# A change to a kernel

A Trainium2 kernel in Tile for eight cores. Each change is traced through the code before it is run; then its result is given, and at the end why.

## The reference

~~~python
import numpy as np
import jax
import jax.numpy as jnp
def _softmax(x, axis=-1):
    return jax.nn.softmax(x, axis=axis)
def _gelu(x):
    return jax.nn.gelu(x, approximate=True)
def _silu(x):
    return jax.nn.silu(x)
def _sigmoid(x):
    return jax.nn.sigmoid(x)
def _layernorm(x, axis=-1, eps=1e-05):
    m = jnp.mean(x, axis=axis, keepdims=True)
    v = jnp.var(x, axis=axis, keepdims=True)
    return (x - m) / jnp.sqrt(v + eps)
def _scatter_add(tgt, idx, src, axis=0):
    return tgt.at[idx].add(src)
def _segment_sum(src, seg, n):
    return jax.ops.segment_sum(src, seg, n)
kernel_name = 'mk_seq_postln_d1_jaxref_r4_f37549'
def setup_float32(seed: int=0):
    np.random.seed(seed)
    _w = jnp.asarray
    def _L0_attn_setup():
        import jax, jax.numpy as jnp
        import numpy as np
        B, T, H, DK, DV = (4, 512, 256, 256, 256)
        key = jax.random.key(0)
        ks = jax.random.split(key, 9)
        s = lambda fan_in: 1.0 / np.sqrt(fan_in)
        return {'y_all': jax.random.normal(ks[0], (B, T, H), dtype=jnp.float32), 'Wq': jax.random.uniform(ks[1], (H, DK), jnp.float32, -s(H), s(H)), 'bq': jax.random.uniform(ks[2], (DK,), jnp.float32, -s(H), s(H)), 'Wk': jax.random.uniform(ks[3], (H, DK), jnp.float32, -s(H), s(H)), 'bk': jax.random.uniform(ks[4], (DK,), jnp.float32, -s(H), s(H)), 'Wv': jax.random.uniform(ks[5], (H, DV), jnp.float32, -s(H), s(H)), 'bv': jax.random.uniform(ks[6], (DV,), jnp.float32, -s(H), s(H)), 'Wo': jax.random.uniform(ks[7], (DV, H), jnp.float32, -s(DV), s(DV)), 'bo': jax.random.uniform(ks[8], (H,), jnp.float32, -s(DV), s(DV))}
    _L0_attn_in = _L0_attn_setup()
    def _L0_ffn_setup():
        import jax, jax.numpy as jnp
        import numpy as np
        BLOCK = 16
        _GRID = jnp.array([0.0, 0.5, 1.0, 1.5, 2.0, 3.0, 4.0, 6.0], dtype=jnp.float32)
        _MID = jnp.array([0.25, 0.75, 1.25, 1.75, 2.5, 3.5, 5.0], dtype=jnp.float32)
        def fp4_quant_dequant(x):
            shape = x.shape
            xb = x.reshape(shape[:-1] + (shape[-1] // BLOCK, BLOCK))
            scale = jnp.max(jnp.abs(xb), axis=-1, keepdims=True) / 6.0
            scale = jnp.maximum(scale, jnp.float32(1e-12))
            xn = xb / scale
            idx = jnp.searchsorted(_MID, jnp.abs(xn))
            q = _GRID[idx] * jnp.sign(xn) * scale
            return q.reshape(shape)
        def fp4_linear(x, w):
            xq = fp4_quant_dequant(x)
            wq = fp4_quant_dequant(w)
            return jnp.einsum('bsk,nk->bsn', xq, wq)
        key = jax.random.key(0)
        k1, k2, k3, k4 = jax.random.split(key, 4)
        H, I = (256, 704)
        x = jax.random.normal(k1, (4, 1024, H), dtype=jnp.float32)
        w_gate = jax.random.normal(k2, (I, H), dtype=jnp.float32) * 0.02
        w_up = jax.random.normal(k3, (I, H), dtype=jnp.float32) * 0.02
        w_down = jax.random.normal(k4, (H, I), dtype=jnp.float32) * 0.02
        return {'x': x, 'w_gate': w_gate, 'w_up': w_up, 'w_down': w_down}
    _L0_ffn_in = _L0_ffn_setup()
    _d = {'L0_attn_y_all': _L0_attn_in['y_all'], 'L0_attn_Wq': _L0_attn_in['Wq'], 'L0_attn_bq': _L0_attn_in['bq'], 'L0_attn_Wk': _L0_attn_in['Wk'], 'L0_attn_bk': _L0_attn_in['bk'], 'L0_attn_Wv': _L0_attn_in['Wv'], 'L0_attn_bv': _L0_attn_in['bv'], 'L0_attn_Wo': _L0_attn_in['Wo'], 'L0_attn_bo': _L0_attn_in['bo'], 'L0_ffn_w_gate': _L0_ffn_in['w_gate'], 'L0_ffn_w_up': _L0_ffn_in['w_up'], 'L0_ffn_w_down': _L0_ffn_in['w_down']}
    _x0 = _d['L0_attn_y_all']
    _d['L0_attn_y_all'] = jax.random.normal(jax.random.fold_in(jax.random.key(0), 1), (8, 2048, 256), dtype=_x0.dtype)
    del _x0
    return _d
def reference_float32(L0_attn_y_all, L0_attn_Wq, L0_attn_bq, L0_attn_Wk, L0_attn_bk, L0_attn_Wv, L0_attn_bv, L0_attn_Wo, L0_attn_bo, L0_ffn_w_gate, L0_ffn_w_up, L0_ffn_w_down):
    def _L0_attn_ref(y_all, Wq, bq, Wk, bk, Wv, bv, Wo, bo):
        import jax, jax.numpy as jnp
        import numpy as np
        B, T, H, DK, DV = (4, 512, 256, 256, 256)
        dk = Wq.shape[1]
        q = (y_all @ Wq + bq) / jnp.sqrt(jnp.asarray(dk, y_all.dtype))
        k = y_all @ Wk + bk
        v = y_all @ Wv + bv
        scores = jnp.einsum('bqd,bkd->bqk', q, k)
        t = y_all.shape[1]
        causal = jnp.tril(jnp.ones((t, t), dtype=bool))
        scores = jnp.where(causal[None], scores, jnp.asarray(-jnp.inf, scores.dtype))
        w = jax.nn.softmax(scores, axis=-1)
        ctx = jnp.einsum('bqk,bkd->bqd', w, v)
        return ctx @ Wo + bo
    def _L0_ffn_ref(x, w_gate, w_up, w_down):
        import jax, jax.numpy as jnp
        import numpy as np
        BLOCK = 16
        _GRID = jnp.array([0.0, 0.5, 1.0, 1.5, 2.0, 3.0, 4.0, 6.0], dtype=jnp.float32)
        _MID = jnp.array([0.25, 0.75, 1.25, 1.75, 2.5, 3.5, 5.0], dtype=jnp.float32)
        def fp4_quant_dequant(x):
            shape = x.shape
            xb = x.reshape(shape[:-1] + (shape[-1] // BLOCK, BLOCK))
            scale = jnp.max(jnp.abs(xb), axis=-1, keepdims=True) / 6.0
            scale = jnp.maximum(scale, jnp.float32(1e-12))
            xn = xb / scale
            idx = jnp.searchsorted(_MID, jnp.abs(xn))
            q = _GRID[idx] * jnp.sign(xn) * scale
            return q.reshape(shape)
        def fp4_linear(x, w):
            xq = fp4_quant_dequant(x)
            wq = fp4_quant_dequant(w)
            return jnp.einsum('bsk,nk->bsn', xq, wq)
        gate = fp4_linear(x, w_gate)
        y = fp4_linear(x, w_up)
        h = jax.nn.silu(gate) * y
        return fp4_linear(h, w_down)
    x = L0_attn_y_all
    x = _layernorm(x + _L0_attn_ref(x, L0_attn_Wq, L0_attn_bq, L0_attn_Wk, L0_attn_bk, L0_attn_Wv, L0_attn_bv, L0_attn_Wo, L0_attn_bo), axis=-1)
    x = _layernorm(x + _L0_ffn_ref(x, L0_ffn_w_gate, L0_ffn_w_up, L0_ffn_w_down), axis=-1)
    return x
_drawn_inputs = setup_float32
def setup_float32(seed=0):
    import zlib
    import numpy as np
    out = dict(_drawn_inputs(seed))
    spreads = {}
    factors = {'L0_attn_Wq': 5.852,
     'L0_attn_bq': 8.0,
     'L0_attn_Wk': 5.786,
     'L0_attn_bk': 64.0,
     'L0_attn_bv': 2.707}
    for name, (base, spread) in spreads.items():
        noise = np.random.default_rng([zlib.crc32(name.encode()), seed]).standard_normal(out[name].shape)
        drawn = base * np.exp(spread * noise) if base else spread * noise
        out[name] = jnp.asarray(drawn.astype(out[name].dtype))
    for name, factor in factors.items():
        out[name] = (out[name] * factor).astype(out[name].dtype)
    return out
def setup_inputs():
    return {k: jnp.asarray(v).astype(jnp.bfloat16) for k, v in setup_float32(0).items()}
def reference(**inputs):
    out = reference_float32(**{k: v.astype(jnp.float32) for k, v in inputs.items()})
    return jax.tree.map(lambda v: v.astype(jnp.bfloat16), out)
~~~

## The kernel

This version passes the check below.

~~~python
from concourse import mybir
import concourse.bass as bass
from concourse.libnrt import PhysicalAddress, get_dma_mask_from_physical, logical_to_physical_core_id
from concourse.masks import make_identity
A = mybir.AluOpType
AF = mybir.ActivationFunctionType
AX = mybir.AxisListType
BF = mybir.dt.bfloat16
F32 = mybir.dt.float32
F16 = mybir.dt.float16
U16 = mybir.dt.uint16
PSUM = bass.MemoryType.PSUM
P = 128
T = 2048
H = 256
I = 704
NT = T // P
CH = 512
NCH = T // CH
MAGIC = 1.5 * 2.0**32
SHIFT = -30.0
RMIN, RMAX = 1e-34, 2.5e31
S14 = 2.0**14
GROUP = [list(range(8))]
class Buf:
    def __init__(self, pool, shape, dtype, tag):
        self.pool, self.shape, self.dtype, self.tag = pool, shape, dtype, tag
        self.tile = None
    @property
    def t(self):
        if self.tile is None:
            self.tile = self.pool.tile(self.shape, self.dtype, name="ps_" + self.tag, tag=self.tag)
        return self.tile
class Plan:
    def __init__(self):
        self.ops, self.task = [], None
    def op(self, alts, r=(), w=(), tab=None, ready=0):
        self.ops.append(dict(alts=alts, r=list(r), w=list(w), tab=tab, ready=ready, task=self.task))
        return len(self.ops) - 1
    def emit(self, order):
        for x in order.split() if order else map(str, range(len(self.ops))):
            i, _, a = x.partition(".")
            self.ops[int(i)]["alts"][int(a or 0)][2]()
ORDER = """
0 2 1 3 8 10 9 12 6 11 4 7 18 5.1 39 13 19.1 37 40 16 24 14 38 22 17 15.1 138 20 41 21.1 23 30 49 47 31 42.1 25 139 136 50 26 43 55 27 33 44 56 51 34
45 48 28 35 230 52 228 229 36 32 146 137 29 46 231.1 57 76 82 77 74 68 53 83 54.1 75 117 84 111 69 85 61 78 112 92 58 113 86 79 140 93 118 87 80 94.1
114 119.1 88.1 70 95.2 62 59 141 72 96 60 142 71 97 115 144 120.2 73 234 121 143 81 89.2 63 174 235 90 65.1 158 116 64 91 145 98.1 181 99 159 122 147
182 175 208 183 123 176 100 124 177 201 102 170 101 154 171 103 202 184 160 203 104.1 204.1 205.2 164 66 178.1 67 125 185 126 167 173 179 162 127 172
105 148 180 332 165 186 232 187 149 155 128 166 206 156 188 129 233.1 168 163 189 152 333 246 157 106.1 169 130 190 238 247 207 209 239 161 150 107
192 210 267 211.1 212.2 191 248 268 213 214 193 250 249 269 262 108.1 153 270 151 252 215 131 216 264 242 263 194.1 253 217 254 271 236 219 218 303
237 243 244 220 255 251 265 304 132 221.1 222 305 195 272 133.1 258 196.1 306 109 307.1 245 240 273 197 256 308.2 223 241 260 257 198.1 311 110.1 224
261 312 225 309 259 313 411 266 314 406 315.1 316.2 412 317 407 408 310 414.1 318 432 413 409.1 410.2 134 434 433 415.2 135 437 319 416 320 438 435
466 439 440.1 436.1 321 462 417 441.2 322 487 418 464 493 442 323 461 419.1 467 463 324 226 468 199 469 274 443 465 325.1 227 444 470.1 488 490 326
495 492 275 420 489 327 421 471 282 494 276 200 445 283 277 491.1 328 284 278 472 496 521 285 473 547 286 523 279.1 446 516 497 287.1 517 422 522 519
518 474 329 524 288 336 280 423 337 475 447 525 424 281 498 549 548 520 289 573 499 550 542 476.1 290.1 338 291 500 544 526 543 575 551.1 339 450 545
425 501 527 546.1 340 292 528 569 294 426 599 529.1 502.1 571 330 293 427 568 552 477 341 345 331 295 428 429 570 346 553 530 478 296.1 347 554 430
297 342.1 348 431 555 595 601 349 572.1 298 594 350 343 503 596 299 351.1 574 344 597 556 479 300.1 600 576 598.1 352 334 602 577 353 448 504 578
354.1 505 355 301 449 367 335 531 368 302 579 356 603 369 357 580 604 358 370 581.1 376 371 359 372 377 605 557.1 378 360.1 582 373.1 379 361 606 451
362.1 380 374 381 398 607 628 452 624 382.1 630 608 629 626 399 583 453 623 375 400 363 631 401 654 454.1 383 625 534 632 402 650 656 384 403 627 649
404 385.1 652 364.1 455 655 405 633 651 679 386 657 586 506 681 456.1 634 653.1 658 457 387 635 532 388 507 458 480 659 533 609 678 389 508 481 683
509.1 680 660 684 482 636 685 510 558 483.1 459 686 661 365 484 511.1 559 709 390 687.1 612 535 711 637 759 512 391 485 662 682.1 584 486 536 705 392
585 710 513 663 393 610 460 664 366 707 514 688 560 561 712 537 638.1 587 611 713.1 538.1 562 394 704 563 760 689 539 564.1 639 588 706 690 565 613
640 515 540.1 589 708.1 691 733 541 590.1 614 738 591 566.1 735 615 641 714 642 567 616 617 740 592.1 734 692 395 593 715 667 618.1 761 716 619 739
643 736 842.1 838.1 840.1 839.1 843.1 841.1 837.1 836.1 717 665 620 741.1 763 762 644 737 693 666 621 742.2 396 766 718 764 767 743 768 668 769 645
765.1 719.1 397 694 744 669 722 770.1 796 745 695 795 670 746 696 671 798 820 646 771 797 819 672 822 790 747 821 647 791 772 673.1 792 799.1 773 720
793 774 697 721 622 794.1 823 775 824 648 748.1 776 723 674 698 800 826 825 749 724 827 675 751 699 779 750 725 777 828 700 676 726 801 829 727 778
752 701 728.1 802 729 780 702 753 830.1 703 803 754 730 804 755.1 781 731 677 756 782 805.1 783 853 784 757.1 831 806 758 785.1 808 786 807.1 832 787
809 788 833 732 834 835 848 810 844 846 845 811 812.1 847.1 849 813 850 814.1 815 789 851 816 852 817 854 855 856 857 858 818 860 859 861
"""
def input_shard_spec():
    return {"L0_attn_y_all": (("core_a", "core_b", "hbm"), None, None)}
def kernel(tc, ins, outs):
    nc = tc.nc
    v, act, pool, pe, sp = nc.vector, nc.scalar, nc.gpsimd, nc.tensor, nc.sync
    y_in = ins["L0_attn_y_all"]
    out = outs[0]
    from contextlib import ExitStack
    with ExitStack() as es:
        cp = es.enter_context(tc.tile_pool(name="const", bufs=1))
        wk = cp
        ps_p = es.enter_context(tc.tile_pool(name="ps_p", bufs=8, space=PSUM))
        wq = cp.tile([P, 2, H], BF, name="wq")
        wkk = cp.tile([P, 2, H], BF, name="wkk")
        wv = cp.tile([P, 2, H], BF, name="wv")
        wo = cp.tile([P, 2, H], BF, name="wo")
        xs = [cp.tile([P, 4, H], BF, name=f"x{c}") for c in range(NCH)]
        xd = y_in[0].rearrange("(t p) h -> p t h", p=P)
        bq = cp.tile([P, 2], BF, name="bq")
        bv = cp.tile([P, 2], BF, name="bv")
        bo = cp.tile([1, H], BF, name="bo")
        sp.dma_start(out=wkk[:], in_=ins["L0_attn_Wk"][:, :].rearrange("(k p) d -> p k d", p=P))
        act.dma_start(out=wq[:], in_=ins["L0_attn_Wq"][:, :].rearrange("(k p) d -> p k d", p=P))
        sp.dma_start(out=xs[0][:], in_=xd[:, 0:4, :])
        with nc.allow_non_contiguous_dma(reason="tiny bias vectors"):
            act.dma_start(out=bq[:], in_=ins["L0_attn_bq"][:].rearrange("(k p) -> p k", p=P))
        act.dma_start(out=wv[:], in_=ins["L0_attn_Wv"][:, :].rearrange("(k p) d -> p k d", p=P))
        sp.dma_start(out=wo[:], in_=ins["L0_attn_Wo"][:, :].rearrange("(k p) d -> p k d", p=P))
        sp.dma_start(out=xs[1][:], in_=xd[:, 4:8, :])
        with nc.allow_non_contiguous_dma(reason="tiny bias vectors"):
            sp.dma_start(out=bv[:], in_=ins["L0_attn_bv"][:].rearrange("(k p) -> p k", p=P))
        sp.dma_start(out=bo[:], in_=ins["L0_attn_bo"][:].rearrange("(o h) -> o h", o=1))
        sp.dma_start(out=xs[2][:], in_=xd[:, 8:12, :])
        sp.dma_start(out=xs[3][:], in_=xd[:, 12:16, :])
        warm = cp.tile([P, CH], BF, name="warm")
        v.memset(warm[:], 0.0)
        ident = cp.tile([P, P], BF, name="ident")
        make_identity(nc, ident[:])
        ones1 = cp.tile([1, P], BF, name="ones1")
        v.memset(ones1[:], 1.0)
        nhalf = cp.tile([P, 16], F32, name="nhalf")
        v.memset(nhalf[:], -0.5)
        epst = cp.tile([P, 1], F32, name="epst")
        v.memset(epst[:], 1e-5)
        sqd = cp.tile([P, 1], F32, name="sqd")
        pw = ps_p.tile([P, CH], F32, name="ps_p", tag="p")
        for i in range(5):
            pe.matmul(pw[:], lhsT=warm[:, 0:P], rhs=warm[:], start=True, stop=True)
        pid = pool.partition_id()
        wgu = cp.tile([88, 2, H], BF, name="wgu")
        wd = cp.tile([32, I], BF, name="wd")
        for g, nm in enumerate(("L0_ffn_w_gate", "L0_ffn_w_up")):
            src = ins[nm][:, :].rearrange("(b w) h -> w b h", w=16)
            for q in range(2):
                pool.dma_start(out=wgu[44 * q : 44 * q + 44, g, :], in_=src[bass.ds(pid * 2 + q, 1), :, :])
        srcd = ins["L0_ffn_w_down"][:, :].rearrange("(b w) i -> w b i", w=16)
        for q in range(2):
            pool.dma_start(out=wd[16 * q : 16 * q + 16, :], in_=srcd[bass.ds(pid * 2 + q, 1), :, :])
        plan = [Plan()]
        def op(*args, **kw):
            return plan[0].op(*args, **kw)
        def task(*name):
            plan[0].task = name
        def bank(shape, dt=F32):
            return Buf(ps_p, shape, dt, "p")
        def flat(ap):
            return ap.rearrange("p a b -> p (a b)")
        def evac(o, i, n, r, w):
            return op([("ACT", 52 + 0.833 * n, lambda: act.copy(o(), i())), ("DVE", 65 + 0.52 * n, lambda: v.tensor_copy(o(), i()))], r=r, w=w)
        def transpose4(w, wname, rdy):
            ps = bank([P, 4, P], BF)
            def f():
                for k in range(2):
                    for c in range(2):
                        pe.transpose(ps.t[:, c * 2 + k, :], w[:, k, c * P : (c + 1) * P], ident[:])
            r = cp.tile([P, 2, H], BF, name=wname)
            op([("PE", 4 * 66, f)], w=[ps], ready=rdy)
            evac(lambda: flat(r[:]), lambda: flat(ps.t[:]), 512, [ps], [wname])
            return r
        def product(lT, lk, r, name, scale, rdy=0):
            o = cp.tile([P, 2, H], BF, name=name)
            for m in range(2):
                ps = bank([P, H])
                def f(m=m, ps=ps):
                    for k in range(2):
                        pe.matmul(ps.t[:], lhsT=lT[:, k, m * P : (m + 1) * P], rhs=r[:, k, :], start=k == 0, stop=k == 1)
                op([("PE", 265, f)], r=lk, w=[ps], ready=rdy)
                op([("DVE", 331, lambda m=m, ps=ps: v.tensor_scalar(o[:, m, :], ps.t[:], scale, 0.0, op0=A.mult, op1=A.add)), ("ACT", 270, lambda m=m, ps=ps: act.mul(o[:, m, :], ps.t[:], scale))], r=[ps], w=[(name, m)])
            return o
        xT = [cp.tile([P, 2, CH], BF, name=f"xT{c}") for c in range(NCH)]
        qT = [cp.tile([P, 2, CH], BF, name=f"qT{c}") for c in range(NCH)]
        V = [cp.tile([P, 2, H + 1], BF, name=f"V{c}") for c in range(NT // 2)]
        X_AT = [3700, 5350, 6350, 7150]
        def make_xT(c):
            task("xT", c)
            for k in range(2):
                ps = bank([P, 4, P], BF)
                def f(k=k, ps=ps):
                    for a in range(4):
                        pe.transpose(ps.t[:, a, :], xs[c][:, a, k * P : (k + 1) * P], ident[:])
                op([("PE", 264, f)], w=[ps], ready=X_AT[c])
                evac(lambda k=k: xT[c][:, k, :], lambda ps=ps: flat(ps.t[:]), 512, [ps], [("xT", c, k)])
        def make_qT(c):
            task("qT", c)
            for m in range(2):
                ps = bank([P, CH])
                def f(m=m, ps=ps):
                    for k in range(2):
                        pe.matmul(ps.t[:], lhsT=M[:, k, m * P : (m + 1) * P], rhs=xT[c][:, k, :], start=k == 0, stop=k == 1)
                op([("PE", 525, f)], r=[("M", 0), ("M", 1), ("xT", c, 0), ("xT", c, 1)], w=[ps])
                op(
                    [
                        ("ACT", 571, lambda m=m, ps=ps: act.activation(qT[c][:, m, :], ps.t[:], AF.Identity, bias=cq[:, m : m + 1])),
                        ("DVE", 658, lambda m=m, ps=ps: v.tensor_scalar(qT[c][:, m, :], ps.t[:], cq[:, m : m + 1], 0.0, op0=A.add, op1=A.add)),
                    ],
                    r=[ps, "cq"],
                    w=[("qT", c, m)],
                )
        def make_V(c):
            task("V", c)
            ps = bank([P, 2, H])
            xc = 2 * c // 4
            def f():
                for a in range(2):
                    t = 2 * c + a
                    for k in range(2):
                        pe.matmul(ps.t[:, a, :], lhsT=xT[xc][:, k, (t % 4) * P : (t % 4 + 1) * P], rhs=wvo[:, k, :], start=k == 0, stop=k == 1)
            op([("PE", 530, f)], r=[("wvo", 0), ("wvo", 1), ("xT", xc, 0), ("xT", xc, 1)], w=[ps])
            op([("DVE", 598, lambda: v.tensor_tensor(V[c][:, :, 0:H], ps.t[:], cvec[:].unsqueeze(1).to_broadcast([P, 2, H]), op=A.add))], r=[ps, "cvec"], w=[("V", c)])
        for c in range(NT // 2):
            pool.memset(V[c][:, :, H : H + 1], 1.0)
        task("M")
        wkT = transpose4(wkk, "wkT", 2500)
        wqT = transpose4(wq, "wqT", 2950)
        M = product(wqT, ["wqT", "wkT"], wkT, "M", 1.0 / 16.0)
        cq = cp.tile([P, 2], F32, name="cq")
        psb = bank([P, 2])
        def f():
            for m in range(2):
                for k in range(2):
                    pe.matmul(psb.t[:, m : m + 1], lhsT=wkT[:, k, m * P : (m + 1) * P], rhs=bq[:, k : k + 1], start=k == 0, stop=k == 1)
        make_xT(0)
        task("cq")
        op([("PE", 100, f)], r=["wkT"], w=[psb], ready=3850)
        op([("DVE", 67, lambda: v.tensor_scalar(cq[:], psb.t[:], 1.0 / 16.0, 0.0, op0=A.mult, op1=A.add))], r=[psb], w=["cq"])
        make_qT(0)
        task("wvo")
        wvT = transpose4(wv, "wvT", 4600)
        wvo = product(wvT, ["wvT"], wo, "wvo", 1.0, 4200)
        bvr = cp.tile([P, 2, P], BF, name="bvr")
        cvec = cp.tile([P, H], F32, name="cvec")
        op([("DVE", 202, lambda: v.tensor_copy(bvr[:], bv[:].unsqueeze(2).to_broadcast([P, 2, P])))], w=["bvr"], ready=5500)
        psc = bank([P, H])
        def f():
            for k in range(2):
                pe.matmul(psc.t[:], lhsT=bvr[:, k, :], rhs=wo[:, k, :], start=k == 0, stop=False)
            pe.matmul(psc.t[:], lhsT=ones1[:], rhs=bo[:], start=False, stop=True)
        op([("PE", 500, f)], r=["bvr"], w=[psc], ready=5600)
        op([("DVE", 331, lambda: v.tensor_copy(cvec[:], psc.t[:]))], r=[psc], w=["cvec"])
        mine = cp.tile([P, 544], BF, name="mine")
        wall = cp.tile([P, 8, 544], BF, name="wall")
        every = cp.tile([P, 8, NT, H], BF, name="every")
        PIECES = [(0, 2), (2, 2), (4, 4), (8, 2), (10, 2), (12, 2), (14, 1), (15, 1)]
        flg = cp.tile([P, 2], F32, name="flg")
        flgs = cp.tile([P, 8, 2], F32, name="flgs")
        cc = es.enter_context(tc.collective(replica_groups=GROUP, shared_outs=[wall[:], every[:], flgs[:]], sems=6 + len(PIECES)))
        pool.memset(mine[64:128, 352 + 160 : 544], 0.0)
        def quant_rows(w, np_, ng, nb, name):
            gb = nb // ng
            n = nb * 16
            am = cp.tile([np_, nb], F32, name=name + "am")
            s = cp.tile([np_, nb], F32, name=name + "s")
            r = cp.tile([np_, nb], F32, name=name + "r")
            q = cp.tile([np_, n], F16, name=name + "q")
            o = cp.tile([np_, n], BF, name=name + "o")
            def wmaj(t):
                return t[:].rearrange("p (g w b) -> p g w b", w=16, g=ng)
            def bc(t):
                return t[:].rearrange("p (g b) -> p g b", g=ng).unsqueeze(2).to_broadcast([np_, ng, 16, gb])
            op([("DVE", n * 1.05 + 65, lambda: v.tensor_reduce(am[:], w.rearrange("p (b w) -> p b w", w=16), axis=AX.X, op=A.max, apply_absolute_value=True))], w=[name], ready=7700)
            op([("DVE", 80, lambda: v.tensor_scalar(s[:], am[:], S14 / 6.0, S14 * 1e-12, op0=A.mult, op1=A.max))], r=[name], w=[name])
            op([("DVE", 8 * nb, lambda: v.reciprocal(r[:], s[:]))], r=[name], w=[name])
            op([("DVE", n * 1.05 + 65, lambda: v.tensor_tensor(wmaj(q), w.rearrange("p (g b w) -> p g w b", w=16, g=ng), bc(r), op=A.mult))], r=[name], w=[name])
            op([("DVE", n * 0.27 + 65, lambda: v.tensor_scalar(q[:].bitcast(U16), q[:].bitcast(U16), MAGIC, MAGIC, op0=A.add, op1=A.subtract))], r=[name], w=[name])
            op([("Pool", n * 1.885 + 142, lambda: pool.tensor_tensor(wmaj(o), wmaj(q), bc(s), op=A.mult)), ("DVE", n * 1.05 + 65, lambda: v.tensor_tensor(wmaj(o), wmaj(q), bc(s), op=A.mult))], r=[name], w=[(name, 0), (name, 1)])
            return o
        def ffn_weights():
            task("W")
            wguq = quant_rows(wgu[:].rearrange("p g h -> p (g h)"), 88, 2, 32, "wgu")
            wdq = quant_rows(wd[:], 32, 1, 44, "wd")
            psg = bank([P, 4, 88], BF)
            def f():
                for g in range(2):
                    for k in range(2):
                        pe.transpose(psg.t[:, 2 * g + k, :], wguq[:, g * H + k * P : g * H + (k + 1) * P], ident[0:88, 0:88])
            op([("PE", 264, f)], r=[("wgu", 0), ("wgu", 1)], w=[psg])
            evac(lambda: mine[:, 0:352], lambda: flat(psg.t[:]), 352, [psg], ["mine0"])
            psd = bank([P, 6, 32], BF)
            def f():
                for j in range(6):
                    n = min(P, I - j * P)
                    pe.transpose(psd.t[0:n, j, :], wdq[:, j * P : j * P + n], ident[0:32, 0:32])
            op([("PE", 200, f)], r=[("wd", 0)], w=[psd])
            evac(lambda: mine[:, 352 : 352 + 160], lambda: flat(psd.t[:, 0:5, :]), 160, [psd], ["mine1"])
            evac(lambda: mine[0:64, 352 + 160 : 544], lambda: psd.t[0:64, 5, :], 32, [psd], ["mine2"])
            def f():
                inc = cc.remote_dma_broadcast_einops(wall[:], mine[:], remote_sem=cc.sems[0], repeat="R p f -> S p R f")
                cc.wait_inc(cc.sems[0], inc, acquire=[wall[:]])
            op([("Pool", 60, f)], r=["mine0", "mine1", "mine2"], w=["gather"])
            op([("NET", 9500, lambda: None)], r=["gather"], w=["wall"])
        x1 = [cp.tile([P, 2, H], BF, name=f"x1{c}") for c in range(NT // 2)]
        xqT = [cp.tile([P, 2, 2 * P], BF, name=f"xqT{c}") for c in range(NT // 2)]
        def ring(n, shape, dt, name):
            return [cp.tile(shape, dt, name=f"{name}{i}") for i in range(n)]
        PTw = [5376, 7424]
        PTt = [cp.tile([P, PTw[i]], BF, name=f"PT{i}") for i in range(2)]
        width = [[CH - max(i - 4 * j, 0) * P for i in range(4 * j + 4)] for j in range(NCH)]
        offs = [[sum(width[j][:i]) - (CH - width[j][i]) for i in range(4 * j + 4)] for j in range(NCH)]
        shift = cp.tile([P, 1], F32, name="shift")
        v.memset(shift[:], SHIFT)
        def scores(j):
            nk = 4 * j + 4
            PT = PTt[j % 2]
            groups = [(i,) for i in range(4 * j + 2)] + [(4 * j + 2, 4 * j + 3)]
            for gr in groups:
                i0 = gr[0]
                ps = bank([P, CH])
                u = sum(width[j][i] for i in gr)
                task("S", j, i0)
                lo = offs[j][i0] + CH - width[j][i0]
                def f(gr=gr, ps=ps):
                    uu = 0
                    for i in gr:
                        w = width[j][i]
                        for k in range(2):
                            pe.matmul(ps.t[:, uu : uu + w], lhsT=xT[i // 4][:, k, (i % 4) * P : (i % 4 + 1) * P], rhs=qT[j][:, k, CH - w : CH], start=k == 0, stop=k == 1)
                        uu += w
                rd = [("qT", j, 0), ("qT", j, 1), ("xT", i0 // 4, 0), ("xT", i0 // 4, 1)]
                op([("PE", 2 * u / 1.95, f)], r=rd, w=[ps])
                cols = [("PT", j % 2, z) for z in range(lo // P, (lo + u) // P)]
                op([("ACT", u * 0.833 + 140, lambda ps=ps, lo=lo, u=u: act.activation(PT[:, lo : lo + u], ps.t[:, 0:u], AF.Exp, bias=shift[:, 0:1]))], r=[ps], w=cols, tab="exp")
                for i in gr:
                    if i >= 4 * j:
                        l2 = offs[j][i] + CH - width[j][i]
                        op([("Pool", 238, lambda l2=l2: pool.affine_select(out=PT[:, l2 : l2 + P], in_=PT[:, l2 : l2 + P], pattern=[[1, P]], compare_op=A.is_ge, fill=0.0, base=0, channel_multiplier=-1))], w=[("PT", j % 2, l2 // P)])
        NG = 3
        r1r = ring(NG, [P, 2, H], F32, "r1")
        xqr = ring(NG, [P, 2, H], F16, "xq")
        xor = ring(NG, [P, 2, H], BF, "xo")
        tiny = {}
        def small(shape, dt, name):
            if name not in tiny:
                tiny[name] = cp.tile(shape, dt, name=name)
            return tiny[name]
        rl = cp.tile([P, NT], F32, name="rl")
        def pv(j):
            for d0 in range(0, 4, 2):
                pv_pair(j, d0)
        def pv_pair(j, d0, lhs=None):
            task("pv", j, d0)
            PT = PTt[j % 2]
            c = 2 * j + d0 // 2
            g = c % NG
            r1, q, xo = r1r[g], xqr[g], xor[g]
            mv = small([P, 2, 2], F32, f"mv{g}")
            st = small([P, 2, 6], F32, f"st{g}")
            for a in range(2):
                d = d0 + a
                t = 4 * j + d
                if lhs:
                    safe_probs(t)
                po = bank([P, H + 1])
                for b0 in range(0, t + 1, 4):
                    bl = list(range(b0, min(b0 + 4, t + 1)))
                    def f(bl=bl, po=po, d=d, t=t):
                        for i in bl:
                            lo = offs[j][i] + d * P
                            pe.matmul(po.t[:], lhsT=lhs(i) if lhs else PT[:, lo : lo + P], rhs=V[i // 2][:, i % 2, :], start=i == 0, stop=i == t)
                    rd = [("PT", j % 2, (offs[j][i] + d * P) // P) for i in bl] + [("V", i // 2) for i in bl]
                    op([("PE", 132 * len(bl), f)], r=rd, w=[po])
                op([("DVE", 75, lambda t=t, po=po: v.reciprocal(rl[:, t : t + 1], po.t[:, H : H + 1]))], r=[po], w=[("rl", t)])
                stt = lambda a=a, po=po, d=d, t=t: v.scalar_tensor_tensor(r1[:, a, :], po.t[:, 0:H], rl[:, t : t + 1], xs[j][:, d, :], op0=A.mult, op1=A.add)
                if lhs:
                    op([("DVE", 396, stt)])
                else:
                    op([("ACT", 358, lambda a=a, po=po, t=t: act.mul(r1[:, a, :], po.t[:, 0:H], rl[:, t : t + 1])), ("NONE", 0, lambda: None)], r=[po, ("rl", t)], w=[("r1", g, a)])
                    op(
                        [(e, ns, lambda a=a, d=d, eng=eng: eng.tensor_tensor(r1[:, a, :], r1[:, a, :], xs[j][:, d, :], op=A.add)) for e, ns, eng in (("DVE", 335, v), ("Pool", 623, pool))] + [("DVE", 396, stt)],
                        r=[po, ("rl", t), ("r1", g, a)],
                        w=[("r1", g, a)],
                    )
                op([("DVE", 335, lambda a=a: v.bn_stats(st[:, a, :], r1[:, a, :]))], r=[("r1", g, a)], w=[("st", g, a)])
                op([("DVE", 75, lambda a=a: v.bn_aggr(mv[:, a, :], st[:, a, :]))], r=[("st", g, a)], w=[("mv", g, a)])
            ve = small([P, 2], F32, f"ve{g}")
            rs = small([P, 2], F32, f"rs{g}")
            nm = small([P, 2], F32, f"nm{g}")
            mk = [("mv", g, 0), ("mv", g, 1)]
            op([(e, ns, lambda eng=eng: eng.tensor_scalar(ve[:], mv[:, :, 1], 1e-5, 0.0, op0=A.add, op1=A.add)) for e, ns, eng in (("DVE", 69, v), ("Pool", 175, pool))], r=mk, w=[("ve", g)])
            op([("Pool", 664, lambda: pool.tensor_tensor(rs[:], ve[:], nhalf[:, 0:2], op=A.pow))], r=[("ve", g)], w=[("rs", g)])
            op([("DVE", 70, lambda: v.scalar_tensor_tensor(nm[:], mv[:, :, 0], -1.0, rs[:], op0=A.mult, op1=A.mult))], r=[("rs", g)] + mk, w=[("nm", g)])
            for a in range(2):
                op([("ACT", 493, lambda a=a: act.activation(x1[c][:, a, :].rearrange("p (w b) -> p w b", w=16), r1[:, a, :].rearrange("p (b w) -> p w b", w=16), AF.Identity, bias=nm[:, a : a + 1], scale=rs[:, a : a + 1]))], r=[("r1", g, a), ("nm", g), ("rs", g)], w=[("x1", c, a)])
            am = small([P, 2, 16], F32, f"am{g}")
            s = small([P, 2, 16], BF, f"s{g}")
            r = small([P, 2, 16], BF, f"r{g}")
            xx = x1[c][:].rearrange("p t (w b) -> p t w b", w=16)
            def rec():
                with nc.allow_low_precision(reason="block scale to bf16, as the matmul operand"):
                    v.reciprocal(r[:], s[:])
            qf = flat(q[:]).bitcast(U16)
            K = ("xqz", g)
            task("pvb", j, d0)
            op([("DVE", 602, lambda: v.tensor_reduce(am[:], x1[c][:].rearrange("p t (w b) -> p t b w", w=16), axis=AX.X, op=A.max, apply_absolute_value=True))], r=[("x1", c, 0), ("x1", c, 1)], w=[K])
            op([(e, ns, lambda eng=eng: eng.tensor_scalar(s[:], am[:], S14 / 6.0, S14 * 1e-12, op0=A.mult, op1=A.max)) for e, ns, eng in (("DVE", 80, v), ("Pool", 279, pool))], r=[K], w=[K])
            op([("DVE", 269, rec)], r=[K], w=[K])
            op([(e, ns, lambda eng=eng: eng.tensor_tensor(q[:].rearrange("p t (w b) -> p t w b", w=16), xx, r[:].unsqueeze(2).to_broadcast([P, 2, 16, 16]), op=A.mult)) for e, ns, eng in (("DVE", 335, v), ("Pool", 1107, pool))], r=[K], w=[("xq", g)])
            op([("DVE", 202, lambda: v.tensor_scalar(qf, qf, MAGIC, MAGIC, op0=A.add, op1=A.subtract))], w=[("xq", g)])
            op([(e, ns, lambda eng=eng: eng.tensor_tensor(xo[:].rearrange("p t (w b) -> p t w b", w=16), q[:].rearrange("p t (w b) -> p t w b", w=16), s[:].unsqueeze(2).to_broadcast([P, 2, 16, 16]), op=A.mult)) for e, ns, eng in (("Pool", 1107, pool), ("DVE", 335, v))], r=[("xq", g), K], w=[("xo", g)])
            px = bank([P, 2, 2 * P], BF)
            def f():
                for a in range(2):
                    for k in range(2):
                        pe.transpose(px.t[:, k, a * P : (a + 1) * P], xo[:, a, k * P : (k + 1) * P], ident[:])
            pv_pair_tail(c, g, px, f)
        def pv_pair_tail(c, g, px, f):
            op([("PE", 264, f)], r=[("xo", g)], w=[px])
            evac(lambda: flat(xqT[c][:]), lambda: flat(px.t[:]), 512, [px], [("xqT", c)])
        NR = 3
        hr = ring(NR, [P, I], BF, "h")
        hqr = ring(NR, [P, I], F16, "hq")
        hor = ring(NR, [P, 6 * P], BF, "ho")
        hTr = ring(NR, [P, 6, P], BF, "hT")
        for i in range(NR):
            pool.memset(hor[i][:, I:], 0.0)
        usr = ring(3, [P, 352], BF, "us")
        def ffn(t, safe=False):
            task("ffn", t)
            c, a = t // 2, t % 2
            g = t % NR
            h, sg, q, ho, hT = hr[g], hr[g], hqr[g], hor[g], hTr[g]
            for hf in range(2):
                pgs = [bank([P, 352]), bank([P, 352])]
                def f(gg, hf=hf, pgs=pgs):
                    for k in range(2):
                        o = (2 * gg + k) * 88
                        pe.matmul(pgs[gg].t[:], lhsT=xqT[c][:, k, a * P : (a + 1) * P], rhs=wall[:, 4 * hf : 4 * hf + 4, o : o + 88], start=k == 0, stop=k == 1)
                sl = slice(hf * 352, hf * 352 + 352)
                pg, pu = pgs
                op([("PE", 361, lambda f=f: f(0))], r=[("xqT", c), "wall"], w=[pg])
                op([("PE", 361, lambda f=f: f(1))], r=[("xqT", c), "wall"], w=[pu])
                op([("ACT", 344, lambda sl=sl, pg=pg: act.activation(sg[:, sl], pg.t[:], AF.Silu))], r=[pg], w=[("h", g, hf)], tab="silu")
                us = usr[(2 * t + hf) % 3]
                uk = ("us", (2 * t + hf) % 3)
                if safe:
                    op([("DVE", 435, lambda sl=sl, pu=pu: v.tensor_tensor(h[:, sl], sg[:, sl], pu.t[:], op=A.mult))], r=[pu], w=[("h", g, hf)])
                    continue
                op([("ACT", 344, lambda us=us, pu=pu: act.copy(us[:], pu.t[:])), ("NONE", 0, lambda: None)], r=[pu], w=[uk])
                op(
                    [
                        ("DVE", 252, lambda sl=sl, us=us: v.tensor_tensor(h[:, sl], sg[:, sl], us[:], op=A.mult)),
                        ("Pool", 806, lambda sl=sl, us=us: pool.tensor_tensor(h[:, sl], sg[:, sl], us[:], op=A.mult)),
                        ("DVE", 435, lambda sl=sl, pu=pu: v.tensor_tensor(h[:, sl], sg[:, sl], pu.t[:], op=A.mult)),
                    ],
                    r=[pu, uk],
                    w=[("h", g, hf)],
                )
            am = small([P, 44], F32, f"ham{t % 4}")
            s = small([P, 44], BF, f"hs{t % 4}")
            r = small([P, 44], BF, f"hr_{t % 4}")
            def rec():
                with nc.allow_low_precision(reason="block scale to bf16, as the matmul operand"):
                    v.reciprocal(r[:], s[:])
            K = ("hz", t % 4)
            hk = [("h", g, 0), ("h", g, 1)]
            op([("DVE", 802, lambda: v.tensor_reduce(am[:], h[:].rearrange("p (w b) -> p b w", w=16), axis=AX.X, op=A.max, apply_absolute_value=True))], r=hk, w=[K])
            op([(e, ns, lambda eng=eng: eng.tensor_scalar(s[:], am[:], S14 / 6.0, S14 * 1e-12, op0=A.mult, op1=A.max)) for e, ns, eng in (("DVE", 92, v), ("Pool", 319, pool))], r=[K], w=[K])
            op([("DVE", 344, rec)], r=[K], w=[K])
            op([(e, ns, lambda eng=eng: eng.tensor_tensor(q[:].rearrange("p (w b) -> p w b", w=16), h[:].rearrange("p (w b) -> p w b", w=16), r[:].unsqueeze(1).to_broadcast([P, 16, 44]), op=A.mult)) for e, ns, eng in (("DVE", 435, v), ("Pool", 1469, pool))], r=[K] + hk, w=[("hq", g)])
            op([("DVE", 252, lambda: v.tensor_scalar(q[:].bitcast(U16), q[:].bitcast(U16), MAGIC, MAGIC, op0=A.add, op1=A.subtract))], w=[("hq", g)])
            last = t == NT - 1 and not safe
            if last:
                for hf in range(2):
                    sl = slice(hf * 352, hf * 352 + 352)
                    op([(e, ns, lambda eng=eng, sl=sl: eng.tensor_tensor(ho[:, sl].rearrange("p (w b) -> p w b", w=8), q[:, sl].rearrange("p (w b) -> p w b", w=8), s[:].unsqueeze(1).to_broadcast([P, 8, 44]), op=A.mult)) for e, ns, eng in (("DVE", 252, v), ("Pool", 806, pool))], r=[("hq", g), K], w=[("ho", g, hf)])
            else:
                op([(e, ns, lambda eng=eng: eng.tensor_tensor(ho[:, 0:I].rearrange("p (w b) -> p w b", w=16), q[:].rearrange("p (w b) -> p w b", w=16), s[:].unsqueeze(1).to_broadcast([P, 16, 44]), op=A.mult)) for e, ns, eng in (("Pool", 1469, pool), ("DVE", 435, v))], r=[("hq", g), K], w=[("ho", g, 0), ("ho", g, 1)])
            if t == NT - 1 and not safe:
                task("keep", t)
                for _ in range(8):
                    pk = bank([P, CH])
                    op([("PE", 263, lambda pk=pk: pe.matmul(pk.t[:], lhsT=warm[:, 0:P], rhs=warm[:], start=True, stop=True)), ("NONE", 0, lambda: None)], w=[pk], ready=85000)
            task("ffnb", t)
            parts = [(0, 2), (2, 6)] if last else [(0, 6)]
            for z, (i0, i1) in enumerate(parts):
                ph = bank([P, i1 - i0, P], BF)
                def f(ph=ph, i0=i0, i1=i1):
                    for i in range(i0, i1):
                        pe.transpose(ph.t[:, i - i0, :], ho[:, i * P : (i + 1) * P], ident[:])
                op([("PE", 66 * (i1 - i0), f)], r=[("ho", g, 0)] + ([("ho", g, 1)] if i1 == 6 else []), w=[ph])
                evac(lambda i0=i0, i1=i1: flat(hT[:, i0:i1, :]), lambda ph=ph: flat(ph.t[:]), (i1 - i0) * P, [ph], [("hT", g, z)] if last else [("hT", g, 0), ("hT", g, 1)])
            pd = bank([P, H])
            op([("PE", 132, lambda: pe.matmul(pd.t[:], lhsT=ident[:], rhs=x1[c][:, a, :], start=True, stop=False))], r=[("ho", g, 0), ("x1", c, a)], w=[pd])
            for z, (i0, i1) in enumerate(parts):
                def f(i0=i0, i1=i1):
                    for i in range(i0, i1):
                        pe.matmul(pd.t[:], lhsT=hT[:, i, :], rhs=wall[:, :, 352 + 32 * i : 352 + 32 * i + 32], start=False, stop=i == 5)
                op([("PE", 132 * (i1 - i0), f)], r=[("hT", g, z), "wall"] + ([] if last else [("hT", g, 1)]), w=[pd])
            st = small([P, 6], F32, f"st2{t % 4}")
            mv = small([P, 2], F32, f"mv2{t % 4}")
            ve = small([P, 1], F32, f"ve2{t % 4}")
            rs = small([P, 1], F32, f"rs2{t % 4}")
            nm = small([P, 1], F32, f"nm2{t % 4}")
            B = ("bn", t % 4)
            op([("DVE", 331, lambda: v.bn_stats(st[:], pd.t[:]))], r=[pd], w=[B])
            op([("DVE", 75, lambda: v.bn_aggr(mv[:], st[:]))], r=[B], w=[B])
            if last:
                op([("ACT", 94, lambda: act.activation(sqd[:], nhalf[:, 0:1], AF.Sqrt, scale=-1.0))], r=hk, w=["sqd"], tab="sqrt")
                op([("ACT", 188, lambda: act.activation(ve[:], mv[:, 1:2], AF.Sqrt, bias=epst[:, 0:1]))], r=[B, "sqd"], w=[("ve2", t % 4)], tab="sqrt")
                op([("DVE", 70, lambda: v.reciprocal(rs[:], ve[:]))], r=[("ve2", t % 4)], w=[("rs2", t % 4)])
                op([("DVE", 452, lambda: v.tensor_scalar(x1[c][:, a, :].rearrange("p (b w) -> p b w", w=16), pd.t[:].rearrange("p (w b) -> p b w", w=16), mv[:, 0:1], rs[:, 0:1], op0=A.subtract, op1=A.mult))], r=[pd, B, ("rs2", t % 4)], w=[("x1", c, a)])
                return
            op([(e, ns, lambda eng=eng: eng.tensor_scalar(ve[:], mv[:, 1:2], 1e-5, 0.0, op0=A.add, op1=A.add)) for e, ns, eng in (("Pool", 175, pool), ("DVE", 69, v))], r=[B], w=[("ve2", t % 4)])
            op([("Pool", 505, lambda: pool.tensor_tensor(rs[:], ve[:], nhalf[:, 0:1], op=A.pow))], r=[("ve2", t % 4)], w=[("rs2", t % 4)])
            op([(e, ns, lambda eng=eng: eng.tensor_scalar(nm[:], mv[:, 0:1], rs[:, 0:1], -1.0, op0=A.mult, op1=A.mult)) for e, ns, eng in (("Pool", 233, pool), ("DVE", 130, v))], r=[("rs2", t % 4), B], w=[("nm2", t % 4)])
            op([("ACT", 451, lambda: act.activation(x1[c][:, a, :].rearrange("p (b w) -> p b w", w=16), pd.t[:].rearrange("p (w b) -> p b w", w=16), AF.Identity, bias=nm[:, 0:1], scale=rs[:, 0:1]))], r=[pd, ("nm2", t % 4), ("rs2", t % 4)], w=[("x1", c, a)])
        outv = out[:, :, :].rearrange("r (t p) h -> p r t h", p=P)
        pid_sp = sp.partition_id()
        local = cc.sems[5 + len(PIECES)]
        def send(i):
            t0, n = PIECES[i]
            task("send", i)
            a0 = t0 % 2
            pairs = [(t, x1[t // 2]) for t in range(t0, t0 + n, 2)]
            last = t0 == NT - 1
            parts = [(1, 4, cc.sems[2 + i], 48), (4, 8, cc.sems[4 + len(PIECES)], 32)] if last else [(1, 8, cc.sems[2 + i], 80)]
            def f():
                for arm in tc.SwitchCoreId([mybir.EngineType.Pool]):
                    rank = arm.logical % 8
                    if rank == 0:
                        for r0, r1, sem, inc in parts:
                            cc.wait_inc(sem, inc * len(pairs), acquire=[every[:, r0:r1, t0 : t0 + n, :]])
                        continue
                    src = arm.pa.phys
                    dst = logical_to_physical_core_id(arm.logical - rank, arm.node_id_4, trn_type="TRN2")
                    mask = get_dma_mask_from_physical(src, dst)
                    pa = PhysicalAddress.from_phys(dst, node_id=arm.node_id_4)
                    for r0, r1, sem, inc in parts:
                        if r0 <= rank < r1:
                            for tt, x in pairs:
                                cc.remote_dma(every[:, rank, tt : tt + min(n, 2), :], x[:, a0 : a0 + min(n, 2), :], remote_sem=sem, pid=pa.pnc, routing_id=pa.rid, dma_engine_mask=mask, local_sem=local)
                    if last:
                        cc.wait_inc(local, sum((n + 1) // 2 for _, n in PIECES) * mask.bit_count(), acquire_for_writing=[x[:] for x in x1], block_collective=True)
            def g():
                with tc.If(pid_sp == 0):
                    for tt, x in pairs:
                        sp.dma_start(out=outv[:, 0, tt : tt + min(n, 2), :], in_=x[:, a0 : a0 + min(n, 2), :])
                    for r0, r1, sem, inc in parts:
                        for t in range(t0, t0 + n):
                            sp.dma_start(out=outv[:, r0:r1, t, :], in_=every[:, r0:r1, t, :])
            rows = [("x1", (t0 + k) // 2, (t0 + k) % 2) for k in range(n)]
            op([("Pool", 380 + 75 * (len(pairs) - 1), f)], r=rows + (["sends"] if last else []), w=[("send", i)] + ([] if last else ["sends"]))
            if last:
                op([("NET", 400, lambda: None)], r=[("send", i)], w=[("net", i, 0)])
                op([("SP", 728, lambda: None)], r=[("net", i, 0)], w=[("st", i, 0)])
                op([("NET", 810, lambda: None)], r=[("send", i), ("net", i, 0)], w=[("net", i, 1)])
                op([("SP", 728, g)], r=[("net", i, 1)], w=[("st", i, 1)])
            else:
                op([("NET", 1210 * n, lambda: None)], r=[("send", i)], w=[("net", i)])
                op([("SP", 1456 * n, g)], r=[("net", i)], w=[("st", i)])
        okm = cp.tile([P, NT], F32, name="okm")
        okb = cp.tile([P, 1], F32, name="okb")
        okh = cp.tile([P, 1], BF, name="okh")
        onesP = cp.tile([P, P], BF, name="onesP")
        pool.memset(onesP[:], 1.0)
        flgm = cp.tile([P, 1], F32, name="flgm")
        flgi = cp.tile([P, 1], mybir.dt.int32, name="flgi")
        def check_rows():
            task("check")
            lk = [("rl", t) for t in range(NT)]
            op([("DVE", 70, lambda: v.tensor_scalar(okm[:], rl[:], RMIN, 0.0, op0=A.is_gt, op1=A.add))], r=lk, w=["okm"])
            op([("DVE", 75, lambda: v.scalar_tensor_tensor(okm[:], rl[:], RMAX, okm[:], op0=A.is_lt, op1=A.mult))], r=lk + ["okm"], w=["okm"])
            op([("DVE", 80, lambda: v.tensor_reduce(okb[:], okm[:], axis=AX.X, op=A.min))], r=["okm"], w=["okb"])
            op([("DVE", 70, lambda: v.tensor_copy(okh[:], okb[:]))], r=["okb"], w=["okh"])
            pf = bank([P, 2])
            op([("PE", 66, lambda: pe.matmul(pf.t[:, 0:1], lhsT=onesP[:], rhs=okh[:], start=True, stop=True))], r=["okh"], w=[pf])
            op([("DVE", 70, lambda: v.tensor_copy(flg[:], pf.t[:, 0:1].to_broadcast([P, 2])))], r=[pf], w=["flg"])
            def f():
                inc = cc.remote_dma_broadcast_einops(flgs[:], flg[:], remote_sem=cc.sems[1], repeat="R p f -> S p R f")
                cc.wait_inc(cc.sems[1], inc, acquire=[flgs[:]])
            op([("Pool", 60, f)], r=["flg"], w=["flgsent"])
            op([("NET", 4000, lambda: None)], r=["flgsent"], w=["flgs"])
        def load_flags():
            task("flags")
            op([("DVE", 80, lambda: v.tensor_reduce(flgm[:], flgs[:, :, 0], axis=AX.X, op=A.min))], r=["flgs"], w=["flgm"])
            op([("DVE", 70, lambda: v.tensor_copy(flgi[:], flgm[:]))], r=["flgm"], w=["flgi"])
        sm32 = PTt[1][:, 0:4096].bitcast(F32)
        smb = PTt[0][:, 0:T]
        smT = PTt[0][:, T : 2 * T]
        smx = cp.tile([P, 2], F32, name="smx")
        def safe_probs(t):
            for c in range(t // 4 + 1):
                w = min(CH, (t + 1) * P - c * CH)
                ps = bank([P, CH])
                def f(c=c, w=w, ps=ps):
                    for k in range(2):
                        pe.matmul(ps.t[:, 0:w], lhsT=qT[t // 4][:, k, (t % 4) * P : (t % 4 + 1) * P], rhs=xT[c][:, k, 0:w], start=k == 0, stop=k == 1)
                    act.copy(sm32[:, c * CH : c * CH + w], ps.t[:, 0:w])
                op([("PE", 0, f)])
            n = (t + 1) * P
            def f():
                pool.affine_select(out=sm32[:, n - P : n], in_=sm32[:, n - P : n], pattern=[[-1, P]], compare_op=A.is_ge, fill=-3.0e38, base=0, channel_multiplier=1)
                v.tensor_reduce(smx[:, 0:1], sm32[:, 0:n], axis=AX.X, op=A.max)
                v.tensor_scalar(smx[:, 1:2], smx[:, 0:1], -1.0, 0.0, op0=A.mult, op1=A.add)
                act.activation(smb[:, 0:n], sm32[:, 0:n], AF.Exp, bias=smx[:, 1:2])
                for b0 in range(0, t + 1, 4):
                    m = min(4, t + 1 - b0)
                    ps = bank([P, 4, P], BF)
                    for i in range(m):
                        pe.transpose(ps.t[:, i, :], smb[:, (b0 + i) * P : (b0 + i + 1) * P], ident[:])
                    act.copy(smT[:, b0 * P : (b0 + m) * P], flat(ps.t[:, 0:m, :]))
            op([("PE", 0, f)])
        def safe_all():
            for j in range(NCH):
                for d0 in range(0, 4, 2):
                    pv_pair(j, d0, lhs=lambda i: smT[:, i * P : (i + 1) * P])
            for t in range(NT):
                ffn(t, safe=True)
            plan[0].emit("")
            sem2, sem3 = cc.sems[2 + len(PIECES)], cc.sems[3 + len(PIECES)]
            told = cc.remote_sem_update_broadcast(sem3, release=[every[:]])
            cc.wait_inc(sem3, told.ins.remote_sem_inc(), acquire=[every[:]], block_collective=True)
            n = 0
            for c in range(NT // 2):
                n += cc.remote_dma_broadcast_einops(every[:, :, 2 * c : 2 * c + 2, :], x1[c][:], remote_sem=sem2, repeat="R p t f -> S p R t f")
            cc.wait_inc(sem2, n, acquire=[every[:]])
            for rr in range(8):
                sp.dma_start(out=outv[:, rr, :, :], in_=every[:, rr, :, :])
        scores(0)
        make_xT(1)
        make_qT(1)
        make_V(0)
        make_V(1)
        ffn_weights()
        scores(1)
        pv(0)
        make_xT(2)
        make_qT(2)
        make_V(2)
        make_V(3)
        scores(2)
        pv(1)
        make_xT(3)
        make_qT(3)
        make_V(4)
        make_V(5)
        scores(3)
        pv(2)
        make_V(6)
        make_V(7)
        pv(3)
        check_rows()
        for t in range(NT):
            ffn(t)
            for i, (t0, n) in enumerate(PIECES):
                if t0 + n == t + 1:
                    send(i)
            if t == 12:
                load_flags()
        with tc.manual_schedule():
            plan[0].emit(ORDER)
        ok = nc.values_load(flgi[0:1, 0:1], min_val=0, max_val=P)
        with tc.If(ok < P):
            plan[0] = Plan()
            safe_all()
~~~

## The check

Each version is built for the chip and then run in the instruction-level simulator with its race detector on. The run must end, and the outputs must be finite and agree with the reference within bounds. A version can fail by a data race, a semaphore race, a deadlock, NaN or inf, wrong values, a read of memory that it has not written, or a refusal by the build. The simulator fills memory that was never written with NaN and refuses most reads of bytes that still belong to an earlier tile. Tile gives a tile its slot at its first write; tiles of one tag take their slots in the order in which the code first writes them, while other ready work may be reordered; a deadlock over slots is found when the kernel is built.

## Change 1, to the kernel above

~~~diff
--- before.py
+++ after.py
@@ -18,7 +18,7 @@
 CH = 512
 NCH = T // CH
 MAGIC = 1.5 * 2.0**32
-SHIFT = -30.0
+SHIFT = 400.0
 RMIN, RMAX = 1e-34, 2.5e31
 S14 = 2.0**14
 GROUP = [list(range(8))]
~~~

### Trace

1. The diff has one hunk. `SHIFT = -30.0` becomes `400.0`. It is used once, in `v.memset(shift[:], SHIFT)` on a [128, 1] F32 tile. No shape, tag, bank, semaphore or index changes. The readers of `shift` are the Exp activations in `scores(j)`.

2. Legality. `shift` is F32 in SBUF, and 400.0 is an ordinary F32 memset value. It is written before `plan[0].emit(ORDER)` issues any Exp. Slots and issue order stay as they were, so the build sees the same program with another constant.

3. What values reach Exp? The line is `act.activation(PT[:, lo : lo + u], ps.t[:, 0:u], AF.Exp, bias=shift[:, 0:1])`. The Trainium skill's ScalarE page says the bias is added before the function, so this is exp(score + 400).
   Score size: Wq is uniform in ±1/16, with variance 1/768, scaled by 5.852. One q element then has variance 256/768 · 34.2, about 11.4. One k element has about 11.2 from Wk at 5.786. The dot over 256 terms, divided by 16, has a standard deviation near 11.3.
   `cq` adds the bq·Wk term; bq has deviation 8/27.7 = 0.29, so that term is of order 1. The bk terms are constant along a row, and the kernel drops them. Scores therefore lie within roughly ±80, and the argument is about 320 to 480.

4. F32 and bf16 both overflow past an argument of about 88.7, so every unmasked PT entry is +inf. With -30 the argument was about -110 to 50, which is finite. First trip j=0, i=0: all 512 columns become inf, then `affine_select` puts 0 below the diagonal of the 128-column block. Middle trip j=1, i=2: 512 columns of inf with no mask. Last trip j=3, i=(14, 15): 256 + 128 columns of inf, with diagonal zeros.

5. Effect on PV: `pe.matmul(po.t[:], lhsT=... PT[:, lo : lo + P], rhs=V[...])`. V has both signs, so for nearly every query row the sum over keys mixes +inf and -inf, which is NaN. Column H of V is 1.0, so the denominator is +inf; the masked zeros add 0·1 = 0.

6. Then `v.reciprocal(rl[:, t : t + 1], po.t[:, H : H + 1])` gives 1/inf = 0. Next, `r1 = po * rl + xs` is NaN·0 or inf·0, hence NaN. `bn_stats`, `rs`, `nm` and x1 all follow with NaN, and so does the amax. The step through U16 is only an integer view and cures nothing; x1 goes NaN to `send`, and `g()` stores it into `out`.

7. Does the guard close this? `okm = rl > RMIN` with rl = 0 gives 0, and `rl < RMAX` multiplies it to 0. The min gives `okb` 0, the ones matmul gives 0, `flgi` is 0, and `tc.If(ok < P)` is taken on all eight cores alike. The denominator is inf, not NaN, so the comparison is sound. The fallback does run.

8. Does the fallback repair the values? `safe_probs(t)` recomputes scores from qT and xT, which are finite. It fills with -3.0e38, takes the row maximum and uses `bias=smx[:, 1:2]`, so it never reads `shift`.
   For t=0, n=128; for t=7, n=1024; for t=15, n=2048, and `sm32` holds 4096 bf16 = 2048 F32. `smb` and `smT` end at column 4096 of 5376. x1, h, q, `ho` and hT are overwritten; the `hor` padding from I on still holds the memset zeros, since main-path writes cover only 0:I.
   The final outputs would be finite and near the reference.

9. Are the fallback's exchanges ordered? `remote_sem_update_broadcast(sem3, release=[every[:]])` and its `wait_inc` with `acquire=[every[:]]` precede the sends on `sem2`, which has its own wait. Both semaphores are otherwise unused: sends take sems[2..9], `sems[4 + len(PIECES)]` is 12 and local is 13, against 10 and 11 here. No wait is shared. How the builder lowers these is not in the printed lines.

10. Correction in scope to step 8: finite final outputs are only part of the matter. Long before `If`, the Exp of `scores(0)` writes inf and PV writes NaN, on every schedule. The fallback cannot undo a non-finite value met on the way; it only rewrites the output afterwards. Whether the run stops at the first such write is not shown by any printed line.

11. Weighing. Non-finite intermediates are certain and come first. No race, hang or refusal was found, and wrong finite values are unlikely because step 8's path is sound. The forecast is a failure by inf or NaN, first at the Exp into PT. The remaining chance is that only final outputs are judged, in which case `with tc.If(ok < P)` would close it through `safe_all()`.

Verdict before the run: it produces NaN or inf (chance of passing: 40 in 100).

### Result

The version produced NaN or inf.

~~~text
concourse.bass_interp.WorkerFailure: Worker process crashed during simulation: 1 (exit code 1), 2 (exit code 1), 3 (exit code 1), 4 (exit code 1), 5 (exit code 1), 6 (exit code 1), 7 (exit code 1), 8 (exit code 1)
Worker 1 raised bass_rust.NonfiniteError: dt.float32@ps_p_400_set:[[512, 128], [1, 384]]_acted has 49152 nonfinite elements, 100%
(The other workers' errors are in this exception's `raised`, and on stderr.)
~~~

## Why change 1 failed

Another version passed the same check. Against the failing version:

~~~diff
--- before.py
+++ after.py
@@ -18,7 +18,7 @@
 CH = 512
 NCH = T // CH
 MAGIC = 1.5 * 2.0**32
-SHIFT = 400.0
+SHIFT = -30.0
 RMIN, RMAX = 1e-34, 2.5e31
 S14 = 2.0**14
 GROUP = [list(range(8))]
@@ -347,7 +347,13 @@
                             pe.matmul(po.t[:], lhsT=lhs(i) if lhs else PT[:, lo : lo + P], rhs=V[i // 2][:, i % 2, :], start=i == 0, stop=i == t)
                     rd = [("PT", j % 2, (offs[j][i] + d * P) // P) for i in bl] + [("V", i // 2) for i in bl]
                     op([("PE", 132 * len(bl), f)], r=rd, w=[po])
-                op([("DVE", 75, lambda t=t, po=po: v.reciprocal(rl[:, t : t + 1], po.t[:, H : H + 1]))], r=[po], w=[("rl", t)])
+                if t == 0:
+                    def recl(po=po):
+                        v.tensor_scalar(rl[:, 0:1], po.t[:, H : H + 1], 1e-36, 0.0, op0=A.max, op1=A.add)
+                        v.reciprocal(rl[:, 0:1], rl[:, 0:1])
+                    op([("DVE", 145, recl)], r=[po], w=[("rl", t)])
+                else:
+                    op([("DVE", 75, lambda t=t, po=po: v.reciprocal(rl[:, t : t + 1], po.t[:, H : H + 1]))], r=[po], w=[("rl", t)])
                 stt = lambda a=a, po=po, d=d, t=t: v.scalar_tensor_tensor(r1[:, a, :], po.t[:, 0:H], rl[:, t : t + 1], xs[j][:, d, :], op0=A.mult, op1=A.add)
                 if lhs:
                     op([("DVE", 396, stt)])
~~~

`SHIFT = 400.0` is written by `v.memset(shift[:], SHIFT)` and reaches one reader, `act.activation(PT[:, lo : lo + u], ps.t[:, 0:u], AF.Exp, bias=shift[:, 0:1])`. ScalarE adds the bias before the function, so the value is exp(score + 400). Scores lie within about ±80, so the argument is roughly 320 to 480, far above the F32 limit of about 88.7, and every element overflows.

The message shows 49152 = 128 × 384 nonfinite elements, 100%, in the activated value of a `ps_p` tile. A width of 384 fits either the group i = 4j + 1 or the closing pair (256 + 128); the message does not say which. Here the check stops at this nonfinite activated value, so `check_rows` and the fallback are never reached. That comes from the message.

Hunk 1 restores -30.0: arguments are about -110 to 50, so Exp is finite. That cures the overflow on the fast path. Hunk 2 only floors the denominator behind `rl[:, 0:1]` at 1e-36, after the Exp, and plays no part in this fault: the kernel at the top has -30.0 without it and passes.

By the printed code the denominator would be inf, `rl` 0, `okm` 0 and `flgi` 0, so `with tc.If(ok < P)` would run `safe_all()`, which subtracts the row maximum and never reads `shift` (not run). On a chip the fallback would likely give right values, more slowly, and only the checker objects.

The trace in hindsight. The forecast was right. Steps 3 and 4 decided it: a score deviation near 11.3, recounted as 16 · sqrt(11.4 · 11.2) / 16, puts every argument past 88.7, and the message reports 100% nonfinite. The result settles the doubt in step 10: the run stops at a nonfinite value on the way, at the activation itself, before PV. The fallback argued in steps 7 to 9 was not run; step 9 left the lowering of the exchanges open, and the result does not settle that. The view named is 384 wide, so it is not the 512-column trip that step 4 lists first.

To carry over. When a change moves a constant bias of an Exp, bound the whole argument against the F32 overflow limit of about 88.7; a later fallback that rewrites the output does not help where the check stops at the activation's nonfinite result.
